# A change to a kernel

A Trainium2 kernel in raw Bass. Each change is traced through the code before it is run; then its result is given, and at the end why.

## The inputs

From the reference program:

~~~python
kernel_name = 'mk_prb_d1_jaxref_r8_3b51a7'
_drawn_inputs = setup_inputs
def setup_inputs(seed: int=0):
    np.random.seed(seed)
    _w = jnp.asarray
    def _L0_attn_setup():
        import jax, jax.numpy as jnp
        import numpy as np
        B, S, D, H = (2, 256, 256, 16)
        HD = D // H
        key = jax.random.key(seed)
        ks = jax.random.split(key, 5)
        scale = 0.02
        return {'hidden_states': jax.random.normal(ks[0], (B, S, D), dtype=jnp.float32), 'Wqkv_w': jax.random.normal(ks[1], (3 * D, D), dtype=jnp.float32) * scale, 'Wqkv_b': jax.random.normal(ks[2], (3 * D,), dtype=jnp.float32) * scale, 'out_w': jax.random.normal(ks[3], (D, D), dtype=jnp.float32) * scale, 'out_b': jax.random.normal(ks[4], (D,), dtype=jnp.float32) * scale}
    _L0_attn_in = _L0_attn_setup()
    def _L0_ffn_setup():
        import jax, jax.numpy as jnp
        import numpy as np
        CAP_FACTOR = 1.25
        MIN_CAPACITY = 4
        def _capacity(num_tokens, num_experts):
            cap = int(np.floor(CAP_FACTOR * num_tokens / num_experts))
            cap += cap % 2
            return max(cap, MIN_CAPACITY)
        key = jax.random.key(seed)
        k1, k2, k3, k4 = jax.random.split(key, 4)
        B, S, H, I, E = (4, 256, 256, 1024, 8)
        inputs = jax.random.normal(k1, (B, S, H), dtype=jnp.float32)
        gate_weight = jax.random.normal(k2, (E, H), dtype=jnp.float32) * np.sqrt(0.1 / H)
        wi = jax.random.normal(k3, (E, H, I), dtype=jnp.float32) * np.sqrt(0.1 / H)
        wo = jax.random.normal(k4, (E, I, H), dtype=jnp.float32) * np.sqrt(0.1 / I)
        return {'inputs': inputs, 'gate_weight': gate_weight, 'wi': wi, 'wo': wo}
    _L0_ffn_in = _L0_ffn_setup()
    _d = {'L0_attn_hidden_states': _L0_attn_in['hidden_states'], 'L0_attn_Wqkv_w': _L0_attn_in['Wqkv_w'], 'L0_attn_Wqkv_b': _L0_attn_in['Wqkv_b'], 'L0_attn_out_w': _L0_attn_in['out_w'], 'L0_attn_out_b': _L0_attn_in['out_b'], 'L0_ffn_gate_weight': _L0_ffn_in['gate_weight'], 'L0_ffn_wi': _L0_ffn_in['wi'], 'L0_ffn_wo': _L0_ffn_in['wo']}
    _x0 = _d['L0_attn_hidden_states']
    _d['L0_attn_hidden_states'] = jax.random.normal(jax.random.fold_in(jax.random.key(seed), 1), (4, 512, 256), dtype=_x0.dtype)
    del _x0
    return _d
def setup_inputs(seed=0):
    import zlib
    import numpy as np
    out = dict(_drawn_inputs(seed))
    spreads = {}
    factors = {'L0_attn_Wqkv_w': 8.0,
     'L0_attn_Wqkv_b': 7.451,
     'L0_attn_out_w': 5.837,
     'L0_attn_out_b': 12.34,
     'L0_ffn_gate_weight': 5.624,
     'L0_ffn_wi': 5.288,
     'L0_ffn_wo': 5.146}
    for name, (base, spread) in spreads.items():
        noise = np.random.default_rng([zlib.crc32(name.encode()), seed]).standard_normal(out[name].shape)
        drawn = base * np.exp(spread * noise) if base else spread * noise
        out[name] = jnp.asarray(drawn.astype(out[name].dtype))
    for name, factor in factors.items():
        out[name] = (out[name] * factor).astype(out[name].dtype)
    return out
~~~

## The kernel

This version passes the check below. Parts that the changes do not touch are left out, as marked.

~~~python
from contextlib import ExitStack
import concourse.bass as bass
from concourse import mybir
F32 = mybir.dt.float32
F32R = mybir.dt.float32r
BF16 = mybir.dt.bfloat16
I32 = mybir.dt.int32
ALU = mybir.AluOpType
ACT = mybir.ActivationFunctionType
AX_X = mybir.AxisListType.X
P = 128
Q_TERMS = (0, 0, 1, 1, 0, 2)
K_TERMS = (0, 1, 0, 1, 2, 0)
def before(index, limit):
    return index < limit if isinstance(index, int) else True
def after(index, limit):
    return index > limit if isinstance(index, int) else True
def transformer_block(nc, x_in, wqkv_in, bqkv_in, wo_in, bo_in, gate_in, wi_in, wout_in, out):
    B, S, D = x_in.shape
    T = B * S
    NT = T // P
    TB = S // P
    KT = D // P
    H = 16
    HD = D // H
    E, _, FF = wi_in.shape
    CAP = int(1.25 * T / E)
    CAP += CAP % 2
    FT = FF // P
    HALF = FT // 2
    SLOTS = E * CAP
    EPS = 1e-5
    SCALE = float(HD) ** -0.5
    NTERM = len(Q_TERMS)
    MAX_ROW = NTERM * HD
    ROWS = MAX_ROW + 2
    HG = 4
    GROUPS = B * H // HG
    PAIRS = GROUPS // 2
    GPB = H // HG
    ROW_TILES = [(r, min(P, CAP - r)) for r in range(0, CAP, P)]
    VG = D + E
    QK_TILES = 2 * KT
    RING = 3
    XT_BANKS = (0, 4)
    STACK = H * S
    assert S == 4 * P and D == 2 * P and FT == 8 and len(ROW_TILES) == 3 and GPB == 4 and HG * HD * 2 == P
    ctx = ExitStack()
    with ctx:
        def sem(name):
            return ctx.enter_context(nc.semaphore(name))
        base = (nc.sbuf_base + 31) // 32 * 32
        ARENA = 206 * 1024
        ctx.enter_context(nc.sbuf_tensor("arena", [P, ARENA // 4], F32))
        cursor = [0]
        def place(name, shape, dtype, at=None):
            size = 2 if dtype == BF16 else 4
            for n in shape[1:]:
                size *= n
            size = (size + 31) // 32 * 32
            offset = cursor[0] if at is None else at
            tensor = nc.alloc_sbuf_tensor_at(name, shape, dtype, offset=base + offset)
            if at is None:
                cursor[0] += size
                assert cursor[0] <= ARENA, (name, cursor[0])
            return tensor, offset + size
        def new(name, shape, dtype):
            return place(name, shape, dtype)[0]
# ... lines 69 to 74 left out
        stack = new("stack", [P, 4 * STACK], BF16)
        xT_h, at = place("xT_h", [P, B, KT, S], F32R, r_stack)
        xT_l, at = place("xT_l", [P, B, KT, S], F32R, at)
        r_second = r_stack + 4 * STACK
        wi_h, at = place("wi_h", [P, KT, FF], F32R, r_second)
        wi_l, at = place("wi_l", [P, KT, FF], F32R, at)
        wo_h, at = place("wo_h", [P, FT, D], F32R, at)
        wo_l, at = place("wo_l", [P, FT, D], F32R, at)
        assert at == r_second + 4 * STACK
        r_probs = cursor[0]
        gh, at = place("gh", [P, FT, CAP], F32R, r_probs)
        gl, at = place("gl", [P, FT, CAP], F32R, at)
        qkr, at = place("qkr", [P, 2, S], F32, at)
        parts, at = place("parts", [P, RING, 3, S], BF16, at)
# ... lines 89 to 96 left out
        poT, at = place("poT", [P, 2, S], F32, r_weights)
        ctx_sb, at = place("ctx_sb", [P, TB, P], F32, at)
        ctxT_h, at = place("ctxT_h", [P, S], F32R, at)
        ctxT_l, at = place("ctxT_l", [P, S], F32R, at)
        vslot, at = place("vslot", [P, 2, TB, HG, 32], F32, at)
        mrow, at = place("mrow", [32, 2, P], BF16, at)
        negm, at = place("negm", [P, 2, HG * TB], F32, at)
        mpart, at = place("mpart", [P, 2, 2, HG * TB], BF16, at)
        rsum, at = place("rsum", [P, 2, TB, HG], F32, at)
        assert at <= cursor[0]
        raw_wi = new("raw_wi", [P, KT, FF], F32)
        raw_wo = new("raw_wo", [P, FT, D], F32)
        zeros = place("zeros", [P, D], F32, cursor[0])[0]
# ... lines 110 to 117 left out
        t_a, at = place("t_a", [P, NT, E], F32, r_yT)
        t_b, at = place("t_b", [P, NT, E], F32, at)
        t_c, at = place("t_c", [P, NT, E], F32, at)
# ... lines 121 to 123 left out
        bvb, at = place("bvb", [P, KT, P], F32, r_rows)
        bvb_h, at = place("bvb_h", [P, KT, P], F32R, at)
        bvb_l, at = place("bvb_l", [P, KT, P], F32R, at)
        assert at <= cursor[0]
        ident = new("ident", [P, P], F32)
        identb = new("identb", [P, P], BF16)
        earlier = new("earlier", [P, P], BF16)
        onesb = new("onesb", [P, P], BF16)
# ... lines 132 to 158 left out
        ps = ctx.enter_context(nc.psum_tensor("ps", [P, 8, 512], F32))
        parts_d = nc.dram_tensor("parts_scratch", [B, 2, 3, D, S], BF16).ap()
        xd_d = nc.dram_tensor("slots_scratch", [SLOTS + T, D], F32).ap()
        yd_d = nc.dram_tensor("expert_rows_scratch", [SLOTS, D], F32).ap()
# ... lines 163 to 176 left out
        d_parts = [sem(f"d_parts{n}") for n in range(RING)]
# ... lines 178 to 182 left out
        d_xd, s_xdT, s_xdh, s_xdl = sem("d_xd"), sem("s_xdT"), sem("s_xdh"), sem("s_xdl")
        s_h, s_gelu, s_gh, s_gl = sem("s_h"), sem("s_gelu"), sem("s_gh"), sem("s_gl")
        s_y, s_yT, s_yb, s_yr, d_y = sem("s_y"), sem("s_yT"), sem("s_yb"), sem("s_yr"), sem("d_y")
        d_gather, s_wy, s_comb = sem("d_gather"), sem("s_wy"), sem("s_comb")
        d_stack = sem("d_stack")
        s_vz, s_vslot = sem("s_vz"), sem("s_vslot")
        s_smax, s_red, s_mhi, s_msplit = sem("s_smax"), sem("s_red"), sem("s_mhi"), sem("s_msplit")
        s_mT, s_mev = sem("s_mT"), sem("s_mev")
# ... lines 191 to 195 left out
        def piece(k, wi_t, wo_t):
            half = k % 2
            if k < 2:
                return wi_t[:, :, half * HALF * P:(half + 1) * HALF * P]
            return wo_t[:, half * HALF:(half + 1) * HALF, :]
# ... lines 201 to 204 left out
        N_QK = B * QK_TILES
        def stack_at(pair, is_k):
            p4 = pair % 4
            return p4 * 2 * HG * S + (p4 // 2) * STACK + (STACK if is_k else 0)
        def wait_used(eng, k, e):
            if k < 2:
                eng.wait_ge(s_h, FT * e + HALF * (k + 1))
            else:
                eng.wait_ge(s_yhalf if k == 2 else s_y, e + 1)
        LOADS_W, LOADS_SMALL = 4, 1
        STACK_LOADS = 2 * NTERM + 1
        block = ctx.enter_context(nc.Block())
        @block.sync
        def _(sp):
            for b in range(B):
                sp.dma_start(acc[:, b * TB:(b + 1) * TB, :], x_tiles[b]).then_inc(d_x[b], 16)
            def load_piece(k, e):
                if after(e, 0):
                    sp.wait_ge(w_lo[k], e)
                if k < 2:
                    src = wi_flat[:, bass.ds(e * KT, KT), (k % 2) * HALF * P:(k % 2 + 1) * HALF * P]
                else:
                    src = wout_flat[:, bass.ds(e * FT + (k % 2) * HALF, HALF), :]
                sp.dma_start(piece(k, raw_wi, raw_wo), src).then_inc(d_raw[k], 16)
            def load_rows(e):
                sp.wait_ge(s_xdT, e)
                sp.dma_start(xd[:, 0:2, :], xd_d[bass.ds(e * CAP, 2 * P), :].rearrange("(t p) d -> p t d", p=P)
                             ).then_inc(d_xd, 16)
                sp.dma_start(xd[0:CAP - 2 * P, 2, :], xd_d[bass.ds(e * CAP + 2 * P, CAP - 2 * P), :]).then_inc(d_xd, 16)
            def store_rows(e):
                sp.wait_ge(s_yr, 2 * e + 2)
                sp.dma_start(yd_d[bass.ds(e * CAP, 2 * P), :].rearrange("(t p) d -> p t d", p=P), y_rows[:, 0:2, :]
                             ).then_inc(d_y, 16)
                sp.dma_start(yd_d[bass.ds(e * CAP + 2 * P, CAP - 2 * P), :], y_rows[0:CAP - 2 * P, 2, :]).then_inc(d_y, 16)
            sp.wait_ge(d_x[B - 1], 16)
            for k in (0, 1, 2, 3):
                load_piece(k, 0)
            for n in range(N_QK):
                b, m = divmod(n, QK_TILES)
                sp.wait_ge(s_lo, n + 1)
                dst = parts_d[b, m // KT].rearrange("c (m p) s -> p c m s", p=P)[:, :, m % KT, :]
                sp.dma_start(dst, parts[:, n % RING, :, :]).then_inc(d_parts[n % RING], 16)
            load_piece(0, 1)
            load_piece(1, 1)
            load_rows(1)
            def expert(e):
                if before(e, E - 2):
                    load_rows(e + 2)
                if after(e, 0):
                    store_rows(e - 1)
                if before(e, E - 1):
                    load_piece(2, e + 1)
                    load_piece(3, e + 1)
                if before(e, E - 2):
                    load_piece(0, e + 2)
                    load_piece(1, e + 2)
            expert(0)
            with sp.Fori(1, E - 2) as e:
                expert(e)
            expert(E - 2)
            def load_stack(b):
                for which, terms in enumerate((Q_TERMS, K_TERMS)):
                    for r, part in enumerate(terms):
                        at = (b % 2) * 2 * STACK + which * STACK
                        dst = stack[r * HD:(r + 1) * HD, at:at + STACK].rearrange("p (h s) -> p h s", s=S)
                        src = parts_d[b, which, part].rearrange("(h d) s -> d h s", d=HD)
                        sp.dma_start(dst, src).then_inc(d_stack, 16)
                at = (b % 2) * 2 * STACK + STACK
                sp.dma_start(stack[MAX_ROW:ROWS, at:at + STACK].rearrange("r (n c) -> r n c", c=P),
                             onesb[0:2, :].unsqueeze(1).to_broadcast([2, STACK // P, P])).then_inc(d_stack, 16)
            for n in range(RING):
                sp.wait_ge(d_parts[n], 16 * ((N_QK - n + RING - 1) // RING))
            load_stack(0)
            expert(E - 1)
            store_rows(E - 1)
            wait_used(sp, 3, E - 1)
            sp.wait_ge(d_stack, 16 * STACK_LOADS)
            load_stack(1)
            def load_max(g, hg):
                sp.wait_ge(s_mev, g + 1)
                at = (g // GPB % 2) * 2 * STACK + hg * HG * S
                for r in range(2):
                    dst = stack[MAX_ROW + r:MAX_ROW + r + 1, at:at + HG * S].rearrange("r (c t) -> r c t", t=P)
                    sp.dma_start(dst, mrow[16 * r:16 * r + 16, g % 2, :]).then_inc(d_mrow[g % 2], 16)
            load_max(0, 0)
            for b in range(B):
                for hg in range(GPB):
# ... lines 292 to 294 left out
                    if hg == 3 and b + 2 < B:
                        sp.wait_ge(s_exp, 16 * GPB * (b + 1) + 2)
                        sp.wait_ge(d_stack, 16 * STACK_LOADS * (b + 2))
                        load_stack(b + 2)
                    if hg == 2 and b > 0:
                        sp.wait_ge(s_acc, GPB * b + 2)
                        sp.dma_start(out_tiles[b - 1], acc[:, (b - 1) * TB:b * TB, :]).then_inc(d_out, 16)
            sp.wait_ge(s_acc, GPB * B + 2)
# ... lines 303 to 341 left out
            def split_low(k, e):
                pool.wait_ge(w_hi[k], e + 1)
                pool.tensor_tensor(piece(k, wi_l, wo_l), piece(k, raw_wi, raw_wo), piece(k, wi_h, wo_h).bitcast(F32),
                                   ALU.subtract).then_inc(w_lo[k], 1)
# ... lines 346 to 349 left out
            def expert(e):
                split_low(3, e)
                if before(e, E - 1):
                    split_low(2, e + 1)
# ... lines 354 to 366 left out
            def copy_v(pair, u):
                g = 2 * pair + u
                if after(g, 1):
                    pool.wait_ge(s_pv, TB * g - TB)
                src = vg[:, bass.ds(pair // 2 * TB, TB), bass.ds(pair % 2 * 2 * HG * HD + u * HG * HD, HG * HD)]
                pool.tensor_copy(vslot[:, u, :, :, 0:HD], src.rearrange("p t (j c) -> p t j c", j=HG)
                                 ).then_inc(s_vslot, 1)
# ... lines 374 to 394 left out
        def _(act):
# ... lines 396 to 400 left out
            def weight_banks():
                for kt in range(KT):
                    yield wT_h[:, kt, 0:512], ps[:, 2 + kt, :]
                for kt in range(KT):
                    yield wT_h[:, kt, 512:512 + VG], ps[:, 4 + kt, 0:VG]
                yield woT_h[:], ps[:, 6, :].rearrange("p (k d) -> p k d", k=KT)
                yield b_cols[:], ps[:, 7, 0:3 * KT]
            def root(b):
                act.wait_ge(s_var, b + 1)
                act.activation(vare[:, b, :], vare[:, b, :], ACT.Sqrt).then_inc(s_root, 1)
# ... lines 411 to 415 left out
            def split_high(k, e):
                act.wait_ge(d_raw[k], 16 * e + 16)
                if after(e, 0):
                    wait_used(act, k, e - 1)
                act.activation(piece(k, wi_h, wo_h), piece(k, raw_wi, raw_wo), ACT.Copy).then_inc(w_hi[k], 1)
# ... lines 421 to 431 left out
            def middle_part(n):
                act.wait_ge(s_r, n + 1)
                act.activation(parts[:, n % RING, 1, :], qkr[:, n % 2, :], ACT.Copy).then_inc(s_mid, 1)
            for n in range(N_QK):
                act.wait_ge(s_qk, n + 1)
                if n >= 2:
                    act.wait_ge(s_r, n - 1)
                if n % 2:
                    if n >= RING:
                        act.wait_ge(d_parts[n % RING], 16 * (n // RING))
                    act.activation(parts[:, n % RING, 0, :], ps[:, 4 + n % 2, :], ACT.Identity,
                                   bias=b_cols[:, n % QK_TILES:n % QK_TILES + 1]).then_inc(s_hi_odd, 1)
# ... lines 444 to 449 left out
            middle_part(N_QK - 1)
            def rows_high(e):
                act.wait_ge(s_xdT, e + 1)
                if after(e, 0):
                    wait_used(act, 1, e - 1)
                act.activation(xdT_h[:], ps[:, 4:6, 0:CAP], ACT.Copy).then_inc(s_xdh, 1)
            def gelu(e, i):
                n = FT * e + i
                act.wait_ge(s_h, n + 1)
                if after(n, 1):
                    act.wait_ge(s_gl, n - 1)
                act.activation(g32[:, i % 2, :], ps[:, i % 2, 0:CAP], ACT.Gelu).then_inc(s_gelu, 1)
            def expert(e):
                for i in range(FT):
                    gelu(e, i)
                    if i == 1:
                        split_high(3, e)
                    if i == 5 and before(e, E - 1):
                        split_high(0, e + 1)
                if before(e, E - 1):
                    split_high(1, e + 1)
                    rows_high(e + 1)
                    split_high(2, e + 1)
                act.wait_ge(s_y, e + 1)
                if after(e, 0):
                    act.wait_ge(s_yb, e)
                act.activation(yT[:], ps[:, 2:4, 0:CAP], ACT.Copy).then_inc(s_yT, 1)
            rows_high(0)
            expert(0)
            with act.Fori(1, E - 1) as e:
                expert(e)
            expert(E - 1)
            def turn_max(g, u):
                act.wait_ge(s_mT, g + 1)
                act.activation(mrow[:, u, :], ps[0:32, 7, 0:P // 2].bitcast(BF16), ACT.Copy).then_inc(s_mev, 1)
            def take_out(g, u):
                act.wait_ge(s_pv, TB * g + TB)
                if after(g, 1):
                    act.wait_ge(s_pt, g - 1)
                act.activation(poT[:, u, :], ps[:, 6, :], ACT.Copy).then_inc(s_po, 1)
            def context_high(q):
                act.wait_ge(s_cT, q + 1)
                act.activation(ctxT_h[:], ps[:, 7, :], ACT.Copy).then_inc(s_cTh, 1)
            def group(p, u):
                g = 2 * p + u
                for st in range(TB):
                    if after(g, 0):
                        act.wait_ge(s_pv, TB * g + st + 1 - TB)
                    for j in range(HG):
                        n = 16 * g + HG * st + j
                        act.wait_ge(s_st, n + 1)
                        act.activation(probs[:, st, j, :], ps[:, 4 + j % 2, :], ACT.Exp, scale=SCALE
                                       ).then_inc(s_exp, 1)
                    if st == 0 and after(g, 0):
                        take_out(g - 1, 1 - u)
                    if st == 1 and (u == 0 or before(p, PAIRS - 1)):
                        turn_max(g + 1, 1 - u)
                if u == 0 and after(p, 0):
                    context_high(p - 1)
            act.sem_inc(s_exp, 2)
            act.wait_ge(s_vz, 2)
            turn_max(0, 0)
            act.wait_ge(s_gl, FT * E)
            wait_used(act, 3, E - 1)
            group(0, 0)
            group(0, 1)
            with act.Fori(1, PAIRS - 1) as p:
                group(p, 0)
# ... lines 518 to 523 left out
        def _(dve):
            ln, route = [0], [0]
            def chain(counter, semaphore, instruction):
                instruction.then_inc(semaphore, 1)
                counter[0] += 1
                dve.wait_ge(semaphore, counter[0])
            def statistics(b):
                dve.wait_ge(d_x[b], 16)
                for t in range(TB):
                    last = dve.bn_stats(stats[:, t, :], acc[:, b * TB + t, :])
                chain(ln, s_ln, last)
                for t in range(TB):
                    last = dve.bn_aggr(mv[:, b, t, :], stats[:, t, :])
                chain(ln, s_ln, last)
                dve.tensor_scalar(vare[:, b, :], mv[:, b, :, 1], EPS, None, ALU.add).then_inc(s_var, 1)
            def normalise_tokens(b):
                dve.wait_ge(s_root, b + 1)
                chain(ln, s_ln, dve.reciprocal(rstd[:, b, :], vare[:, b, :]))
                for t in range(TB):
                    last = dve.tensor_scalar(xn[:, b * TB + t, :], acc[:, b * TB + t, :], mv[:, b, t, 0:1],
                                             rstd[:, b, t:t + 1], ALU.subtract, ALU.mult)
                last.then_inc(s_xn, 1)
            def weight_banks():
                for kt in range(KT):
                    yield wT_l[:, kt, 0:512], ps[:, 2 + kt, :], wT_h[:, kt, 0:512]
                for kt in range(KT):
                    yield wT_l[:, kt, 512:512 + VG], ps[:, 4 + kt, 0:VG], wT_h[:, kt, 512:512 + VG]
                yield woT_l[:], ps[:, 6, :].rearrange("p (k d) -> p k d", k=KT), woT_h[:]
# ... lines 552 to 576 left out
            def per_tile(column):
                return column[:].unsqueeze(2).to_broadcast([P, NT, E])
            def per_expert(row):
                return row[:, :].unsqueeze(1).to_broadcast([P, NT, E])
# ... lines 581 to 601 left out
            def weights_of_tokens():
                chain(route, s_route, dve.tensor_scalar(keep[:], c_b[:], float(CAP), None, ALU.is_lt))
                dve.tensor_tensor(from_slot[:], c_c[:], keep[:], ALU.mult).then_inc(s_index, 1)
                dve.wait_ge(s_exp8, 1)
                chain(route, s_route, dve.tensor_reduce(c_a[:], t_b[:], AX_X, ALU.add))
                chain(route, s_route, dve.reciprocal(weight[:], c_a[:]))
                dve.tensor_tensor(weight[:], weight[:], keep[:], ALU.mult).then_inc(s_index, 1)
            def split_low(k, e):
                dve.wait_ge(w_hi[k], e + 1)
                dve.tensor_tensor(piece(k, wi_l, wo_l), piece(k, raw_wi, raw_wo), piece(k, wi_h, wo_h).bitcast(F32),
                                  ALU.subtract).then_inc(w_lo[k], 1)
            def low_part(n):
                dve.wait_ge(s_mid, n + 1)
                dve.tensor_tensor(parts[:, n % RING, 2, :], qkr[:, n % 2, :], parts[:, n % RING, 1, :], ALU.subtract
                                  ).then_inc(s_lo, 1)
            for n in range(N_QK):
                dve.wait_ge(s_qkf, n + 1)
                if n % 2 == 0:
                    if n >= RING:
                        dve.wait_ge(d_parts[n % RING], 16 * (n // RING))
                    dve.tensor_copy(parts[:, n % RING, 0, :], qkf[:, n % 2, :]).then_inc(s_hi_even, 1)
                dve.wait_ge(s_hi_odd if n % 2 else s_hi_even, n // 2 + 1)
                if n >= 2:
                    dve.wait_ge(s_lo, n - 1)
                dve.tensor_tensor(qkr[:, n % 2, :], qkf[:, n % 2, :], parts[:, n % RING, 0, :], ALU.subtract
                                  ).then_inc(s_r, 1)
                if n:
                    low_part(n - 1)
                if n in (12, 14):
                    split_low(n // 2 - 6, 0)
            low_part(N_QK - 1)
            weights_of_tokens()
            def rows_low(e):
                dve.wait_ge(s_xdh, e + 1)
                dve.tensor_tensor(xdT_l[:], ps[:, 4:6, 0:CAP], xdT_h[:].bitcast(F32), ALU.subtract
                                  ).then_inc(s_xdl, 1)
            def rows_back(e):
                dve.wait_ge(s_yb, e + 1)
                if after(e, 0):
                    dve.wait_ge(d_y, 32 * e)
                dve.tensor_copy(y_rows[:, 0:2, :], ps[:, 6, :].rearrange("p (t d) -> p t d", d=D)).then_inc(s_yr, 1)
                dve.tensor_copy(y_rows[0:CAP - 2 * P, 2, :], ps[0:CAP - 2 * P, 7, 0:D]).then_inc(s_yr, 1)
            def expert(e):
                for i in range(FT):
                    n = FT * e + i
                    dve.wait_ge(s_gelu, n + 1)
                    if i % HALF == 0 and after(e, 0):
                        wait_used(dve, 2 + i // HALF, e - 1)
                    dve.tensor_copy(gh[:, i, :], g32[:, i % 2, :]).then_inc(s_gh, 1)
                    dve.wait_ge(s_gh, n + 1)
                    dve.tensor_tensor(gl[:, i, :], g32[:, i % 2, :], gh[:, i, :].bitcast(F32), ALU.subtract
                                      ).then_inc(s_gl, 1)
                    if i == 3 and after(e, 0):
                        rows_back(e - 1)
                    if i == 6 and before(e, E - 1):
                        split_low(0, e + 1)
                if before(e, E - 1):
                    split_low(1, e + 1)
                    rows_low(e + 1)
            rows_low(0)
            expert(0)
            with dve.Fori(1, E - 1) as e:
                expert(e)
            expert(E - 1)
            rows_back(E - 1)
            dve.sem_inc(s_acc, 2)
            def reduce_max(g, u, c):
                dve.wait_ge(s_smax, 8 * g + c + 1)
                col = c // 2 * TB + c % 2 * 2
                dve.tensor_reduce(negm[:, u, col:col + 2], ps[:, 2 * (c % 2):2 * (c % 2) + 2, :], AX_X, ALU.max,
                                  negate=True).then_inc(s_red, 1)
            def split_max(g, u):
                dve.wait_ge(s_red, 8 * g + 8)
                if after(g, 1):
                    dve.wait_ge(s_mT, g - 1)
                dve.tensor_copy(mpart[:, u, 0, :], negm[:, u, :]).then_inc(s_mhi, 1)
                dve.wait_ge(s_mhi, g + 1)
                dve.tensor_tensor(mpart[:, u, 1, :], negm[:, u, :], mpart[:, u, 0, :], ALU.subtract
                                  ).then_inc(s_msplit, 1)
            def normalise(g, u):
                dve.wait_ge(s_pt, g + 1)
                rows = ps[:, 7, :].rearrange("p (i j c) -> p i j c", i=TB, j=HG)
                dve.reciprocal(rsum[:, u], rows[:, :, :, HD]).then_inc(s_rs, 1)
                dve.wait_ge(s_rs, g + 1)
                dst = ctx_sb[:, :, u * HG * HD:(u + 1) * HG * HD].rearrange("p i (j c) -> p i j c", j=HG)
                dve.tensor_tensor(dst, rows[:, :, :, 0:HD], rsum[:, u].unsqueeze(3).to_broadcast([P, TB, HG, HD]),
                                  ALU.mult).then_inc(s_ctx, 1)
            def context_low(q):
                dve.wait_ge(s_cTh, q + 1)
                dve.tensor_tensor(ctxT_l[:], ps[:, 7, :], ctxT_h[:].bitcast(F32), ALU.subtract).then_inc(s_cTl, 1)
            def accumulate(q, half):
                dve.wait_ge(s_op, 2 * q + half + 1)
                tiles = acc[:, bass.ds(q // 2 * TB + 2 * half, 2), :]
                dve.tensor_tensor(tiles, ps[:, 7, :].rearrange("p (i d) -> p i d", i=2), tiles, ALU.add
                                  ).then_inc(s_acc, 1)
            def group(p, u):
                g = 2 * p + u
                more = before(p, PAIRS - 1)
                for st in range(TB):
                    if more:
                        reduce_max(g + 2, u, 2 * st)
                        reduce_max(g + 2, u, 2 * st + 1)
                    if st == 0 and u == 1 and after(p, 0):
                        accumulate(p - 1, 0)
                    if st == 2 and after(g, 0):
                        normalise(g - 1, 1 - u)
                if more:
                    split_max(g + 2, u)
                if u == 0 and after(p, 0):
                    context_low(p - 1)
                if u == 1 and after(p, 0):
                    accumulate(p - 1, 1)
            for g in range(2):
                for c in range(8):
                    reduce_max(g, g, c)
                split_max(g, g)
            group(0, 0)
            group(0, 1)
            dve.wait_ge(s_comb, B)
            with dve.Fori(1, PAIRS - 1) as p:
                group(p, 0)
                group(p, 1)
# ... lines 724 to 730 left out
        def _(pe):
            pe.wait_ge(s_const, 4)
            pe.wait_ge(d_w, 16 * LOADS_W)
            def turn(dst, src, identity):
                return pe.transpose(dst, src, identity)
            def product(dst, w_parts, x_parts, first, last):
                (wh, wl), (xh, xl) = w_parts, x_parts
                pe.matmul(dst, wh, xh, start=first, stop=False)
                pe.matmul(dst, wl, xh, start=False, stop=False)
                return pe.matmul(dst, wh, xl, start=False, stop=last)
# ... lines 741 to 755 left out
            def turn_tokens(b):
                pe.wait_ge(s_xn, b + 1)
                if b >= 2:
                    pe.wait_ge(s_xTl, b - 1)
                for kt in range(KT):
                    for t in range(TB):
                        last = turn(ps[:, XT_BANKS[b % 2] + kt, t * P:(t + 1) * P], xn[:, b * TB + t, kt * P:(kt + 1) * P], ident[:])
                last.then_inc(s_xT, 1)
# ... lines 764 to 785 left out
            def count():
                pe.wait_ge(s_oneh, 1)
                pe.matmul(ps[:, 6, 256:256 + P], hot, onesb[:], start=True, stop=True).then_inc(s_count, 1)
            def rank():
                pe.wait_ge(s_countb, 1)
                pe.wait_ge(s_mask, 5)
                pe.matmul(ps[:, 6, 0:NT * E], earlier[:], hot, start=True, stop=False)
                pe.matmul(ps[:, 6, 0:NT * E], countsb[:], tiles_before[:], start=False, stop=True).then_inc(s_rank, 1)
            for n in range(N_QK):
                b, m = divmod(n, QK_TILES)
# ... lines 796 to 802 left out
                    pe.wait_ge(s_xTl, B)
                for kt in range(KT):
                    col = slice(m * P, (m + 1) * P)
                    last = product(ps[:, 4 + n % 2, :], (wT_h[:, kt, col], wT_l[:, kt, col]),
                                   (xT_h[:, b, kt, :], xT_l[:, b, kt, :]), kt == 0, kt == KT - 1)
                last.then_inc(s_qk, 1)
            def turn_rows(e):
                if after(e, 0):
                    pe.wait_ge(d_xd, 32 * e)
                else:
                    pe.wait_ge(d_xd0, 32)
                if after(e, 0):
                    pe.wait_ge(s_xdl, e)
                for kt in range(KT):
                    for r, (at, rows) in enumerate(ROW_TILES):
                        last = turn(ps[:, 4 + kt, at:at + rows], xd[0:rows, r, kt * P:(kt + 1) * P], ident[0:rows, 0:rows])
                last.then_inc(s_xdT, 1)
            def turn_back(e):
                pe.wait_ge(s_yT, e + 1)
                if after(e, 0):
                    pe.wait_ge(s_yr, 2 * e)
                for r, (at, rows) in enumerate(ROW_TILES):
                    for kt in range(KT):
                        to = r % 2 * D + kt * P
                        last = turn(ps[0:rows, 6 + r // 2, to:to + P], yT[:, kt, at:at + rows], ident[:])
                last.then_inc(s_yb, 1)
            def expert(e):
                for i in range(FT):
                    n = FT * e + i
                    if i % HALF == 0:
                        pe.wait_ge(w_lo[i // HALF], e + 1)
                    if i == 0:
                        pe.wait_ge(s_xdl, e + 1)
                    if after(n, 1):
                        pe.wait_ge(s_gelu, n - 1)
                    for kt in range(KT):
                        col = slice(i * P, (i + 1) * P)
                        last = product(ps[:, i % 2, 0:CAP], (wi_h[:, kt, col], wi_l[:, kt, col]),
                                       (xdT_h[:, kt, :], xdT_l[:, kt, :]), kt == 0, kt == KT - 1)
                    last.then_inc(s_h, 1)
                    if i == 2 and after(e, 0):
                        turn_back(e - 1)
                    if i == 5 and before(e, E - 1):
                        turn_rows(e + 1)
                if after(e, 0):
                    pe.wait_ge(s_yT, e)
                for i in range(FT):
                    if i % HALF == 0:
                        pe.wait_ge(w_lo[2 + i // HALF], e + 1)
                    pe.wait_ge(s_gl, FT * e + i + 1)
                    for m in range(KT):
                        col = slice(m * P, (m + 1) * P)
                        last = product(ps[:, 2 + m, 0:CAP], (wo_h[:, i, col], wo_l[:, i, col]),
                                       (gh[:, i, :], gl[:, i, :]), i == 0, i == FT - 1)
                    if i == HALF - 1:
                        last.then_inc(s_yhalf, 1)
                last.then_inc(s_y, 1)
            pe.wait_ge(s_qkf, N_QK)
            pe.wait_ge(s_vg, NT)
            turn_rows(0)
            expert(0)
            with pe.Fori(1, E - 1) as e:
                expert(e)
            expert(E - 1)
            turn_back(E - 1)
            pe.wait_ge(s_gelu, FT * E)
            pe.wait_ge(s_yT, E)
            pe.wait_ge(s_xdl, E)
            pe.wait_ge(s_yr, 2 * E)
            woT_hf, woT_lf = (m[:].rearrange("p k d -> p (k d)") for m in (woT_h, woT_l))
            def max_scores(p, u, c):
                n = 8 * (2 * p + u) + c
                if after(n, 1):
                    pe.wait_ge(s_red, n - 1)
                at = (u * HG + c // 2) * S
                for i in range(2):
                    col = at + (c % 2 * 2 + i) * P
                    last = pe.matmul(ps[:, 2 * (c % 2) + i, :], stack[0:MAX_ROW, bass.ds(stack_at(p, False) + col, P)],
                                     stack[0:MAX_ROW, bass.ds(stack_at(p, True) + at, S)], start=True, stop=True)
                last.then_inc(s_smax, 1)
            def turn_max(g, u):
                pe.wait_ge(s_msplit, g + 1)
                turn(ps[0:2 * HG * TB, 7, 0:P // 2].bitcast(BF16), mpart[:, u].rearrange("p r c -> p (r c)"), identb[:]
                     ).then_inc(s_mT, 1)
            def scores(p, u, st, j):
                n = 16 * (2 * p + u) + HG * st + j
                pe.wait_ge(s_exp, n + 1)
                at = (u * HG + j) * S
                pe.matmul(ps[:, 4 + j % 2, :], stack[0:ROWS, bass.ds(stack_at(p, True) + at + st * P, P)],
                          stack[0:ROWS, bass.ds(stack_at(p, False) + at, S)], start=True, stop=True).then_inc(s_st, 1)
            def weigh(g, u, st):
                pe.wait_ge(s_exp, 16 * g + HG * st + HG + 2)
                if st == 0:
                    pe.wait_ge(s_vslot, g + 1)
                    if after(g, 0):
                        pe.wait_ge(s_po, g)
                for j in range(HG):
                    last = pe.matmul(ps[32 * j:32 * j + 32, 6, :], vslot[:, u, st, j, :], probs[:, st, j, :],
                                     start=(st == 0), stop=(st == TB - 1))
                last.then_inc(s_pv, 1)
            def turn_out(g, u):
                pe.wait_ge(s_po, g + 1)
                for i in range(TB):
                    last = turn(ps[:, 7, i * P:(i + 1) * P], poT[:, u, i * P:(i + 1) * P], ident[:])
                last.then_inc(s_pt, 1)
            def turn_context(q):
                pe.wait_ge(s_ctx, 2 * q + 2)
                for i in range(TB):
                    last = turn(ps[:, 7, i * P:(i + 1) * P], ctx_sb[:, i, :], ident[:])
                last.then_inc(s_cT, 1)
            def project(q, half):
                rows = bass.ds(q % 2 * D, D)
                for i in range(2):
                    col = slice((2 * half + i) * P, (2 * half + i + 1) * P)
                    last = product(ps[:, 7, i * D:(i + 1) * D], (ctxT_h[:, col], ctxT_l[:, col]),
                                   (woT_hf[:, rows], woT_lf[:, rows]), True, True)
                last.then_inc(s_op, 1)
            def group(p, u):
                g = 2 * p + u
                more = before(p, PAIRS - 1)
                if more and u == 0:
                    pe.wait_ge(d_stack, 16 * STACK_LOADS * ((p + 1) // 2 + 1))
                pe.wait_ge(d_mrow[u], 32 * p + 32)
                for st in range(TB):
                    for j in range(HG):
                        scores(p, u, st, j)
                        if j % 2 and more:
                            max_scores(p + 1, u, 2 * st + j // 2)
                        if j == 1:
                            if st:
                                weigh(g, u, st - 1)
                            elif after(g, 0):
                                weigh(g - 1, 1 - u, TB - 1)
                    if st == 0 and u == 1 and after(p, 0):
                        pe.wait_ge(s_cTh, p)
                        pe.wait_ge(s_cTl, p)
                        project(p - 1, 0)
                    if st == 1 and (u == 0 or more):
                        pe.wait_ge(s_mev, g + 1)
                        if after(g, 1):
                            pe.wait_ge(s_ctx, g - 1)
                        if after(p, 0):
                            pe.wait_ge(s_acc, 2 * p + u)
                        turn_max(g + 1, 1 - u)
                    if st == 2 and after(g, 0):
                        if u == 0 or more:
                            pe.wait_ge(s_mev, g + 2)
                        else:
                            pe.wait_ge(s_acc, 2 * p + 1)
                        turn_out(g - 1, 1 - u)
                    if st == 3 and u == 0 and after(p, 0):
                        turn_context(p - 1)
                    if st == 3 and u == 1 and after(p, 0):
                        pe.wait_ge(s_ctx, g)
                        project(p - 1, 1)
            pe.wait_ge(d_stack, 16 * STACK_LOADS)
            for u in range(2):
                for c in range(8):
                    max_scores(0, u, c)
                    if u == 1 and c == 3:
                        turn_max(0, 0)
            group(0, 0)
            group(0, 1)
            with pe.Fori(1, PAIRS - 1) as p:
                group(p, 0)
                group(p, 1)
            group(PAIRS - 1, 0)
# ... lines 970 to 979 left out
_INS = ["L0_attn_hidden_states", "L0_attn_Wqkv_w", "L0_attn_Wqkv_b", "L0_attn_out_w", "L0_attn_out_b",
        "L0_ffn_gate_weight", "L0_ffn_wi", "L0_ffn_wo"]
def kernel(**inputs):
# ... lines 983 to 988 left out
    for name in _INS:
        a = _np.ascontiguousarray(inputs[name])
        arrays[f"in_{name}"] = a
        args.append(nc.dram_tensor(f"in_{name}", a.shape, _mybir.dt.from_np(a.dtype), kind="ExternalInput").ap())
    shape = arrays["in_" + _INS[0]].shape
    args.append(nc.dram_tensor("out_0", shape, _mybir.dt.float32, kind="ExternalOutput").ap())
# ... lines 995 to 998 left out
~~~

## The check

Each version is built for the chip and then run in the instruction-level simulator with its race detector on. The run must end, and the outputs must be finite and agree with the reference within bounds. A version can fail by a data race, a semaphore race, a deadlock, NaN or inf, wrong values, a read of memory that it has not written, or a refusal by the build. The simulator fills memory that was never written with NaN and refuses most reads of bytes that still belong to an earlier tile.

## Change 1, to the kernel above

~~~diff
--- before.py
+++ after.py
@@ -236,6 +236,16 @@
                 sp.dma_start(yd_d[bass.ds(e * CAP, 2 * P), :].rearrange("(t p) d -> p t d", p=P), y_rows[:, 0:2, :]
                              ).then_inc(d_y, 16)
                 sp.dma_start(yd_d[bass.ds(e * CAP + 2 * P, CAP - 2 * P), :], y_rows[0:CAP - 2 * P, 2, :]).then_inc(d_y, 16)
+            def load_stack(b):
+                for which, terms in enumerate((Q_TERMS, K_TERMS)):
+                    for r, part in enumerate(terms):
+                        at = (b % 2) * 2 * STACK + which * STACK
+                        dst = stack[r * HD:(r + 1) * HD, at:at + STACK].rearrange("p (h s) -> p h s", s=S)
+                        src = parts_d[b, which, part].rearrange("(h d) s -> d h s", d=HD)
+                        sp.dma_start(dst, src).then_inc(d_stack, 16)
+                at = (b % 2) * 2 * STACK + STACK
+                sp.dma_start(stack[MAX_ROW:ROWS, at:at + STACK].rearrange("r (n c) -> r n c", c=P),
+                             onesb[0:2, :].unsqueeze(1).to_broadcast([2, STACK // P, P])).then_inc(d_stack, 16)
             sp.wait_ge(d_x[B - 1], 16)
             for k in (0, 1, 2, 3):
                 load_piece(k, 0)
@@ -247,6 +257,9 @@
             load_piece(0, 1)
             load_piece(1, 1)
             load_rows(1)
+            for n in range(RING):
+                sp.wait_ge(d_parts[n], 16 * ((N_QK - n + RING - 1) // RING))
+            load_stack(0)
             def expert(e):
                 if before(e, E - 2):
                     load_rows(e + 2)
@@ -262,19 +275,6 @@
             with sp.Fori(1, E - 2) as e:
                 expert(e)
             expert(E - 2)
-            def load_stack(b):
-                for which, terms in enumerate((Q_TERMS, K_TERMS)):
-                    for r, part in enumerate(terms):
-                        at = (b % 2) * 2 * STACK + which * STACK
-                        dst = stack[r * HD:(r + 1) * HD, at:at + STACK].rearrange("p (h s) -> p h s", s=S)
-                        src = parts_d[b, which, part].rearrange("(h d) s -> d h s", d=HD)
-                        sp.dma_start(dst, src).then_inc(d_stack, 16)
-                at = (b % 2) * 2 * STACK + STACK
-                sp.dma_start(stack[MAX_ROW:ROWS, at:at + STACK].rearrange("r (n c) -> r n c", c=P),
-                             onesb[0:2, :].unsqueeze(1).to_broadcast([2, STACK // P, P])).then_inc(d_stack, 16)
-            for n in range(RING):
-                sp.wait_ge(d_parts[n], 16 * ((N_QK - n + RING - 1) // RING))
-            load_stack(0)
             expert(E - 1)
             store_rows(E - 1)
             wait_used(sp, 3, E - 1)
@@ -453,6 +453,9 @@
                 if after(e, 0):
                     wait_used(act, 1, e - 1)
                 act.activation(xdT_h[:], ps[:, 4:6, 0:CAP], ACT.Copy).then_inc(s_xdh, 1)
+            def turn_max(g, u):
+                act.wait_ge(s_mT, g + 1)
+                act.activation(mrow[:, u, :], ps[0:32, 7, 0:P // 2].bitcast(BF16), ACT.Copy).then_inc(s_mev, 1)
             def gelu(e, i):
                 n = FT * e + i
                 act.wait_ge(s_h, n + 1)
@@ -470,6 +473,8 @@
                     split_high(1, e + 1)
                     rows_high(e + 1)
                     split_high(2, e + 1)
+                else:
+                    turn_max(0, 0)
                 act.wait_ge(s_y, e + 1)
                 if after(e, 0):
                     act.wait_ge(s_yb, e)
@@ -479,9 +484,6 @@
             with act.Fori(1, E - 1) as e:
                 expert(e)
             expert(E - 1)
-            def turn_max(g, u):
-                act.wait_ge(s_mT, g + 1)
-                act.activation(mrow[:, u, :], ps[0:32, 7, 0:P // 2].bitcast(BF16), ACT.Copy).then_inc(s_mev, 1)
             def take_out(g, u):
                 act.wait_ge(s_pv, TB * g + TB)
                 if after(g, 1):
@@ -507,8 +509,6 @@
                 if u == 0 and after(p, 0):
                     context_high(p - 1)
             act.sem_inc(s_exp, 2)
-            act.wait_ge(s_vz, 2)
-            turn_max(0, 0)
             act.wait_ge(s_gl, FT * E)
             wait_used(act, 3, E - 1)
             group(0, 0)
@@ -631,6 +631,23 @@
                     split_low(n // 2 - 6, 0)
             low_part(N_QK - 1)
             weights_of_tokens()
+            def reduce_max(g, u, c):
+                dve.wait_ge(s_smax, 8 * g + c + 1)
+                col = c // 2 * TB + c % 2 * 2
+                dve.tensor_reduce(negm[:, u, col:col + 2], ps[:, 2 * (c % 2):2 * (c % 2) + 2, :], AX_X, ALU.max,
+                                  negate=True).then_inc(s_red, 1)
+            def split_max(g, u):
+                dve.wait_ge(s_red, 8 * g + 8)
+                if after(g, 1):
+                    dve.wait_ge(s_mT, g - 1)
+                dve.tensor_copy(mpart[:, u, 0, :], negm[:, u, :]).then_inc(s_mhi, 1)
+                dve.wait_ge(s_mhi, g + 1)
+                dve.tensor_tensor(mpart[:, u, 1, :], negm[:, u, :], mpart[:, u, 0, :], ALU.subtract
+                                  ).then_inc(s_msplit, 1)
+            def first_max(e, half):
+                dve.wait_ge(s_smax, 2 * e + half + 1)
+                dve.tensor_reduce(negm[:].rearrange("p u c -> p (u c)")[:, bass.ds(e * TB + 2 * half, 2)], ps[:, 4:6, :], AX_X, ALU.max, negate=True
+                                  ).then_inc(s_red, 1)
             def rows_low(e):
                 dve.wait_ge(s_xdh, e + 1)
                 dve.tensor_tensor(xdT_l[:], ps[:, 4:6, 0:CAP], xdT_h[:].bitcast(F32), ALU.subtract
@@ -651,6 +668,8 @@
                     dve.wait_ge(s_gh, n + 1)
                     dve.tensor_tensor(gl[:, i, :], g32[:, i % 2, :], gh[:, i, :].bitcast(F32), ALU.subtract
                                       ).then_inc(s_gl, 1)
+                    if i in (1, 4):
+                        first_max(e, i // 4)
                     if i == 3 and after(e, 0):
                         rows_back(e - 1)
                     if i == 6 and before(e, E - 1):
@@ -662,22 +681,10 @@
             expert(0)
             with dve.Fori(1, E - 1) as e:
                 expert(e)
+            split_max(0, 0)
             expert(E - 1)
             rows_back(E - 1)
             dve.sem_inc(s_acc, 2)
-            def reduce_max(g, u, c):
-                dve.wait_ge(s_smax, 8 * g + c + 1)
-                col = c // 2 * TB + c % 2 * 2
-                dve.tensor_reduce(negm[:, u, col:col + 2], ps[:, 2 * (c % 2):2 * (c % 2) + 2, :], AX_X, ALU.max,
-                                  negate=True).then_inc(s_red, 1)
-            def split_max(g, u):
-                dve.wait_ge(s_red, 8 * g + 8)
-                if after(g, 1):
-                    dve.wait_ge(s_mT, g - 1)
-                dve.tensor_copy(mpart[:, u, 0, :], negm[:, u, :]).then_inc(s_mhi, 1)
-                dve.wait_ge(s_mhi, g + 1)
-                dve.tensor_tensor(mpart[:, u, 1, :], negm[:, u, :], mpart[:, u, 0, :], ALU.subtract
-                                  ).then_inc(s_msplit, 1)
             def normalise(g, u):
                 dve.wait_ge(s_pt, g + 1)
                 rows = ps[:, 7, :].rearrange("p (i j c) -> p i j c", i=TB, j=HG)
@@ -711,10 +718,7 @@
                     context_low(p - 1)
                 if u == 1 and after(p, 0):
                     accumulate(p - 1, 1)
-            for g in range(2):
-                for c in range(8):
-                    reduce_max(g, g, c)
-                split_max(g, g)
+            split_max(1, 1)
             group(0, 0)
             group(0, 1)
             dve.wait_ge(s_comb, B)
@@ -806,13 +810,24 @@
                     last = product(ps[:, 4 + n % 2, :], (wT_h[:, kt, col], wT_l[:, kt, col]),
                                    (xT_h[:, b, kt, :], xT_l[:, b, kt, :]), kt == 0, kt == KT - 1)
                 last.then_inc(s_qk, 1)
+            def turn_max(g, u):
+                pe.wait_ge(s_msplit, g + 1)
+                turn(ps[0:2 * HG * TB, 7, 0:P // 2].bitcast(BF16), mpart[:, u].rearrange("p r c -> p (r c)"), identb[:]
+                     ).then_inc(s_mT, 1)
+            def first_max(e, half):
+                if after(e, 0) or half:
+                    pe.wait_ge(s_red, 2 * e + half)
+                for i in range(2):
+                    last = pe.matmul(ps[:, 4 + i, :], stack[0:MAX_ROW, bass.ds(e * S + (2 * half + i) * P, P)],
+                                     stack[0:MAX_ROW, bass.ds(e * S + STACK, S)], start=True, stop=True)
+                last.then_inc(s_smax, 1)
             def turn_rows(e):
                 if after(e, 0):
                     pe.wait_ge(d_xd, 32 * e)
                 else:
                     pe.wait_ge(d_xd0, 32)
                 if after(e, 0):
-                    pe.wait_ge(s_xdl, e)
+                    pe.wait_ge(s_red, 2 * e)
                 for kt in range(KT):
                     for r, (at, rows) in enumerate(ROW_TILES):
                         last = turn(ps[:, 4 + kt, at:at + rows], xd[0:rows, r, kt * P:(kt + 1) * P], ident[0:rows, 0:rows])
@@ -840,6 +855,13 @@
                         last = product(ps[:, i % 2, 0:CAP], (wi_h[:, kt, col], wi_l[:, kt, col]),
                                        (xdT_h[:, kt, :], xdT_l[:, kt, :]), kt == 0, kt == KT - 1)
                     last.then_inc(s_h, 1)
+                    if i in (1, 3):
+                        if not after(e, 0):
+                            pe.wait_ge(d_stack, 16 * STACK_LOADS)
+                        first_max(e, i // 3)
+                    if i == 6 and not before(e, E - 1):
+                        pe.wait_ge(s_yr, 2 * E - 2)
+                        turn_max(0, 0)
                     if i == 2 and after(e, 0):
                         turn_back(e - 1)
                     if i == 5 and before(e, E - 1):
@@ -864,10 +886,11 @@
             with pe.Fori(1, E - 1) as e:
                 expert(e)
             expert(E - 1)
+            pe.wait_ge(s_mev, 1)
             turn_back(E - 1)
             pe.wait_ge(s_gelu, FT * E)
             pe.wait_ge(s_yT, E)
-            pe.wait_ge(s_xdl, E)
+            pe.wait_ge(s_red, 2 * E)
             pe.wait_ge(s_yr, 2 * E)
             woT_hf, woT_lf = (m[:].rearrange("p k d -> p (k d)") for m in (woT_h, woT_l))
             def max_scores(p, u, c):
@@ -880,10 +903,6 @@
                     last = pe.matmul(ps[:, 2 * (c % 2) + i, :], stack[0:MAX_ROW, bass.ds(stack_at(p, False) + col, P)],
                                      stack[0:MAX_ROW, bass.ds(stack_at(p, True) + at, S)], start=True, stop=True)
                 last.then_inc(s_smax, 1)
-            def turn_max(g, u):
-                pe.wait_ge(s_msplit, g + 1)
-                turn(ps[0:2 * HG * TB, 7, 0:P // 2].bitcast(BF16), mpart[:, u].rearrange("p r c -> p (r c)"), identb[:]
-                     ).then_inc(s_mT, 1)
             def scores(p, u, st, j):
                 n = 16 * (2 * p + u) + HG * st + j
                 pe.wait_ge(s_exp, n + 1)
@@ -955,12 +974,6 @@
                     if st == 3 and u == 1 and after(p, 0):
                         pe.wait_ge(s_ctx, g)
                         project(p - 1, 1)
-            pe.wait_ge(d_stack, 16 * STACK_LOADS)
-            for u in range(2):
-                for c in range(8):
-                    max_scores(0, u, c)
-                    if u == 1 and c == 3:
-                        turn_max(0, 0)
             group(0, 0)
             group(0, 1)
             with pe.Fori(1, PAIRS - 1) as p:
~~~

### Trace

1. The hunks in order.
   - SP: `load_stack` is defined earlier. The `d_parts` waits and `load_stack(0)` move from before `expert(E - 1)` to before `expert(0)`. This touches `stack`, `parts_d` and `d_stack`.
   - ACT: `turn_max(0, 0)` moves into the `else` arm of the last expert. `act.wait_ge(s_vz, 2)` goes.
   - DVE: `reduce_max` and `split_max` are hoisted. A new `first_max` reads banks 4:6, writes `negm` and increments `s_red`; it runs after i = 1 and i = 4.
   - DVE: `split_max(0, 0)` goes before the last expert. The sixteen opening reductions go, and `split_max(1, 1)` stays.
   - PE: `turn_max` is hoisted. A new `first_max` writes banks 4 and 5 and increments `s_smax`, at i = 1 and i = 3. `turn_rows` waits on `s_red` instead of `s_xdl`.
   - PE: `turn_max(0, 0)` goes at i = 6 of the last expert. `s_mev` is waited for before `turn_back(E - 1)`, the final `s_xdl` wait becomes `s_red >= 2E`, and the opening `max_scores` block goes with its `d_stack` wait.

2. Constants: S = 512, B = 4, T = 2048, E = 8, CAP = 320, STACK = 8192, MAX_ROW = 96, TB = HG = 4, N_QK = 16, STACK_LOADS = 13.

3. Does the early `load_stack(0)` overwrite `xT_h`/`xT_l` while they are still read?
   - Those two tensors take 16 KiB each at `r_stack`, which is 32768 bytes. Batch 0 fills elements 0 to 16383, also 32768 bytes, so it covers exactly them.
   - The `d_parts` waits are 96, 80 and 80, so all sixteen q/k projections have been stored.
   - The V and gate projection also reads xT. SP has passed `load_rows(1)`, which waits `s_xdT >= 1`. That increment comes from `turn_rows(0)`, issued after `pe.wait_ge(s_vg, NT)`. The Trainium skill (TensorE) says matmuls complete in program order, so every earlier PE read of xT is finished.
   - The expert weights start at `r_second`, beyond the write. `s_xdT` closes this.

4. Sources of the load.
   - `parts_d` is complete by the same waits.
   - `onesb` is one of the constants made before PE's work, which leads to SP through `s_qk` and `s_lo`.
   - Any other tenant of `r_stack` in lines left out cannot be judged.

5. Are the operands the same as in the removed block?
   - Old head at `(u*HG + c//2)*S` with column tile `c%2*2 + i`. New: `e*S + (2*half+i)*P`, with e = 4u + c//2 and half = c%2. `stack_at(0, False)` is 0 and the K side is STACK, so they match.
   - Old `negm` column is 16u + 4(c//2) + 2(c%2). New flat column is 4e + 2*half. For e = 5, half = 1 both give 22; e = 7, half = 1 gives 30 and 31, the last two.
   - The moving operand has 512 columns, one bank per matmul. The reduction's output is [P, 2] fp32 in SBUF, legal on VectorE.

6. Banks 4 and 5, expert 0.
   - PE waits `s_xdl >= 1` at i = 0, so ACT's and DVE's reads of the turned rows are over. At i = 1 it waits `d_stack >= 208` and writes half 0.
   - DVE waits `s_smax >= 1`, reduces, and `s_red` becomes 1. PE at i = 3 waits `s_red >= 1` and writes half 1. DVE at i = 4 waits `s_smax >= 2`, giving `s_red` 2.
   - PE at i = 5 runs `turn_rows(1)`, waiting `s_red >= 2`.

7. Middle expert 4: `first_max` waits `s_red >= 8`, then 9; DVE waits `s_smax` 9, then 10; `turn_rows(5)` waits `s_red >= 10`. The dropped `s_xdl >= e` in `turn_rows(e)` is implied, since the preceding expert waited for that value at i = 0. Last expert: `s_red` 14 and 15 are waited for, and 16 results. Bank ownership passes by a wait each time.

8. Can these waits form a cycle?
   - DVE at i = 1 needs PE's i = 1 work, whose `first_max` waits, for e > 0, for `s_red >= 2e` from the previous expert. PE at i = 3 needs DVE's i = 1, hence gelu 1, already fed.
   - PE at i = 5 needs DVE's i = 4. That lies behind `rows_back(e-1)` at i = 3, which needs `turn_back(e-1)`, issued at PE's i = 2. Its `d_y` wait concerns `store_rows(e-2)`, which SP issues in `expert(e-1)` after `load_rows(e+1)`. That load waits `s_xdT >= e+1`, met in PE's expert e-1.
   - For expert 0, SP issued `load_rows(1)` and the stack load before waiting for `s_xdT >= 2`. No cycle forms.

9. The first transpose of maxima.
   - DVE's `split_max(0, 0)` runs after experts 0 to 6, with `s_red` heading to 14. It waits for 8, which covers `negm[:, 0]`.
   - PE at i = 6 of expert 7 waits `s_yr >= 14`, after `rows_back(6)` has read banks 6 and 7, and `s_msplit >= 1`. It writes bank 7.
   - ACT in its `else` arm waits `s_mT >= 1` after gelu 7, and writes `mrow`. Within the Fori `before` is True, so no stray copy of this arm is built.
   - `turn_back(7)` reuses bank 7 only after `s_mev >= 1`. ACT does not need `turn_back(7)` before that increment.

10. `split_max(1, 1)` waits `s_red >= 16` and takes `s_mhi` to 2. PE's `turn_max(1, 1)` in group 0 waits `s_msplit >= 2`, with bank 7 released by `s_yr >= 16`. `scores` writes banks 4 and 5 after PE saw `s_red >= 16`. `max_scores(1, 0, 0)` has n = 16, waits 15 and uses banks 0 and 1, freed by `s_gelu >= 64`. DVE expects `s_smax >= 17` there. The counts continue without a gap.

11. Does the removed `s_vz` wait leave something open?
    - ACT reads no `vslot`. PE reads it in `weigh`, under `pe.wait_ge(s_vslot, g + 1)`, an increment on Pool's `copy_v`. The `vslot` fill and any Pool wait on `s_vz` are left out.
    - If Pool makes the fill, the order of the copy behind it rests on those lines. Nothing printed depends on ACT's wait.

12. Is `negm` free as early as expert 0?
    - Sizes from `r_weights`: poT 4096, ctx_sb 2048, ctxT 2×2048, vslot 4096, mrow 512. So `negm` begins at byte 14848, `mrow` at 14336.
    - The earlier tenants are in lines left out. If they are projection weights or staging, PE's `s_qkf >= 16` and `s_vg >= NT` precede `s_smax >= 1`. A Pool reader there cannot be excluded, but none is printed.

13. `d_stack` and `d_mrow`: SP still waits 208 before `load_stack(1)`, and that load also follows `wait_used(sp, 3, E - 1)`. `load_max(0, 0)` waits `s_mev >= 1` and writes rows 96 and 97, which the early matmuls over rows 0:96 do not read. All their reads precede `s_y = 8` too.

14. Forecast: nothing printed breaks. The riskiest new access is the early stack load over xT, closed by `sp.wait_ge(s_xdT, e)` in `load_rows(1)` behind PE's `s_vg` wait. What remains is the hidden tenancy under `negm` and `mrow`, and the dropped `s_vz` wait. A pass is expected.

Verdict before the run: it passes the check (chance of passing: 77 in 100).

### Result

The version passed the check.

## Why change 1 passed

A near version read memory that it had not written, or went out of bounds:

~~~text
RuntimeError: Attempt to read data for sbuf tensor negm_77 (id: 35) accessed memory that's potentially conflicting with
  - negm_row_76 (line 62, 
~~~

From that version to this one:

~~~diff
--- before.py
+++ after.py
@@ -101,5 +101,4 @@
         vslot, at = place("vslot", [P, 2, TB, HG, 32], F32, at)
         mrow, at = place("mrow", [32, 2, P], BF16, at)
-        negm_row = place("negm_row", [P, 2 * HG * TB], F32, at)[0]
         negm, at = place("negm", [P, 2, HG * TB], F32, at)
         mpart, at = place("mpart", [P, 2, 2, HG * TB], BF16, at)
@@ -455,4 +454,7 @@
                     wait_used(act, 1, e - 1)
                 act.activation(xdT_h[:], ps[:, 4:6, 0:CAP], ACT.Copy).then_inc(s_xdh, 1)
+            def turn_max(g, u):
+                act.wait_ge(s_mT, g + 1)
+                act.activation(mrow[:, u, :], ps[0:32, 7, 0:P // 2].bitcast(BF16), ACT.Copy).then_inc(s_mev, 1)
             def gelu(e, i):
                 n = FT * e + i
@@ -472,4 +474,6 @@
                     rows_high(e + 1)
                     split_high(2, e + 1)
+                else:
+                    turn_max(0, 0)
                 act.wait_ge(s_y, e + 1)
                 if after(e, 0):
@@ -481,7 +485,4 @@
                 expert(e)
             expert(E - 1)
-            def turn_max(g, u):
-                act.wait_ge(s_mT, g + 1)
-                act.activation(mrow[:, u, :], ps[0:32, 7, 0:P // 2].bitcast(BF16), ACT.Copy).then_inc(s_mev, 1)
             def take_out(g, u):
                 act.wait_ge(s_pv, TB * g + TB)
@@ -509,6 +510,4 @@
                     context_high(p - 1)
             act.sem_inc(s_exp, 2)
-            act.wait_ge(s_vz, 2)
-            turn_max(0, 0)
             act.wait_ge(s_gl, FT * E)
             wait_used(act, 3, E - 1)
@@ -648,5 +647,5 @@
             def first_max(e, half):
                 dve.wait_ge(s_smax, 2 * e + half + 1)
-                dve.tensor_reduce(negm_row[:, bass.ds(e * TB + 2 * half, 2)], ps[:, 4:6, :], AX_X, ALU.max, negate=True
+                dve.tensor_reduce(negm[:].rearrange("p u c -> p (u c)")[:, bass.ds(e * TB + 2 * half, 2)], ps[:, 4:6, :], AX_X, ALU.max, negate=True
                                   ).then_inc(s_red, 1)
             def rows_low(e):
@@ -888,4 +887,5 @@
                 expert(e)
             expert(E - 1)
+            pe.wait_ge(s_mev, 1)
             turn_back(E - 1)
             pe.wait_ge(s_gelu, FT * E)
~~~

The place most easily broken is the handover of the maxima. `first_max` must write the bytes that `split_max` reads, under the name it reads them by. Here its output is `negm[:].rearrange("p u c -> p (u c)")[:, bass.ds(e * TB + 2 * half, 2)]`, and `split_max` reads `negm[:, u, :]`: one tensor, with columns running from 0 (e = 0, half = 0) to 30 and 31 (e = 7, half = 1). `dve.wait_ge(s_red, 8 * g + 8)` orders the read behind the eight reductions of each group.

The near version placed `negm_row` at `at` and kept only `[0]`, so `at` did not advance and `negm` took the same offset. It wrote through `negm_row` and read through `negm`. The message names exactly that pair: a read of `negm_77` conflicting with `negm_row_76`. The blamed read is likely the `tensor_copy` in `split_max`, since the message does not print the instruction. The rule comes from the check's text and the message: most reads of bytes last written as another tensor, under a new name, are refused. The addresses were the same, so the checker tracks ownership by tensor.

The shared PSUM banks 4 and 5 are held by `pe.wait_ge(s_red, 2 * e + half)` and by the `s_red` wait in `turn_rows`.

The trace in hindsight. The forecast was right. Step 5 decided the maxima: it recounted the flat columns (22 and 30) and so matched writer to reader, but it did not say that both use the name `negm`, which is what the near version lacked. Steps 6, 7 and 9 close the bank handovers, and step 8 closes the cycle question; their counts (8, 9, 10, 14, 16) recount correctly, as do the byte offsets 14336 and 14848 in step 12. Steps 4, 11 and 12 rested on left-out lines: other tenants of `r_stack`, the filler of `vslot`, and earlier tenants under `negm` and `mrow`. The pass settles these doubts for the checker; it does not settle them for the chip.

To carry over. When a new producer writes a buffer in a flat layout while an existing consumer reads it in another, check that both reach the bytes through views of one tensor, and not through a second tensor placed at the same offset.
